# A change to a kernel

A Trainium2 kernel in raw Bass. Each change is traced through the code before it is run; then its result is given, and at the end why.

## The inputs

The reference program's inputs, by name, type and shape:

~~~text
x: float32 [32, 128, 128]
ctx_512: float32 [32, 128, 64]
g_xattn: float32 [1]
g_ffn: float32 [1]
L0_xattn_Wq: float32 [128, 1024]
L0_xattn_Wk: float32 [64, 1024]
L0_xattn_Wv: float32 [64, 1024]
L0_xattn_Wo: float32 [1024, 128]
L0_xattn_bo: float32 [128]
L0_ffn_gate_w: float32 [32, 128]
L0_ffn_gate_bias: float32 [32]
L0_ffn_expert_gate: float32 [32, 64, 128]
L0_ffn_expert_up: float32 [32, 64, 128]
L0_ffn_expert_down: float32 [32, 128, 64]
L0_ffn_shared_gate: float32 [128, 128]
L0_ffn_shared_up: float32 [128, 128]
L0_ffn_shared_down: float32 [128, 128]
~~~

## The kernel

This version passes the check below. Parts that the changes do not touch are left out, as marked.

~~~python
from contextlib import ExitStack
import concourse.bass as bass
from concourse import mybir
F32 = mybir.dt.float32
F32R = mybir.dt.float32r
BF16 = mybir.dt.bfloat16
I32 = mybir.dt.int32
ACT = mybir.ActivationFunctionType
ALU = mybir.AluOpType
AX_X = mybir.AxisListType.X
P = 128
NB = 32
D = 128
HEADS, HD, CD = 16, 64, 64
PAIRS = HEADS // 2
CB = 4
NCH = NB // CB
CT = CB * P
NE, EI = 32, 64
# ... lines 20 to 24 left out
WSTEP = WCOLS // NB
SCALE = float(HD) ** -0.5
# ... lines 27 to 38 left out
SLOTS = 6
# ... lines 40 to 50 left out
LATE = {NB - 2: 3, NB - 1: 12}
NORM_AT = {(8, 1): NB - 1}
def build(nc, x, ctx_nat, ctx_t, g_xattn, g_ffn, wq_t, wk_t, wv_t, wo, bo, router_t, router_bias, experts, out):
    with ExitStack() as stack:
        def sb(name, shape, dt=F32):
            return stack.enter_context(nc.sbuf_tensor(name, shape, dt))
        def sem(name):
            return stack.enter_context(nc.semaphore(name))
        def raw(ap):
            return ap.bitcast(F32)
        def flat(ap, n):
            return ap.rearrange({3: "p a b -> p (a b)", 4: "p a b c -> p (a b c)"}[n])
        x_sb = sb("x_sb", [P, NB, D])
# ... lines 64 to 71 left out
        wq_pair, wk_diag, wv_diag, wo_pair = (
# ... lines 73 to 79 left out
        a_hi = sb("a_hi", [P, PAIRS, P], F32R)
        a_lo = sb("a_lo", [P, PAIRS, P], F32R)
# ... lines 82 to 92 left out
        mean_var = sb("mean_var", [P, 2, NB, 2])
        mean_var_now = sb("mean_var_now", [P, CB, 2])
        ln_small = sb("ln_small", [P, 8, 2 * CB])
        rstd = sb("rstd", [P, 2, NB])
# ... lines 97 to 114 left out
        silu_low, risen = spare[:, 0:CB * NE], spare[:, CB * NE:2 * CB * NE]
        ln_large = spare[:, 0:8 * NB_SEAM].rearrange("p (k n) -> p k n", k=8)
        top_in_group = silu_low.rearrange("p (b g k) -> p b g k", b=CB, g=GROUPS)
        group_score = sb("group_score", [P, CB, GROUPS + 6])
        group_pick = sb("group_pick", [P, CB, 8])
        group_mask = sb("group_mask", [P, CB, GROUPS])
        masked = sb("masked", [P, CB, NE])
        expert_top = sb("expert_top", [P, CB, 8])
        expert_left = sb("expert_left", [P, CB, NE])
        weight = sb("weight", [P, CB, NE])
        weight_inv = sb("weight_inv", [P, CB])
        weight_rows = sb("weight_rows", [NE, CT])
        wbc = sb("wbc", [P, WBC_SLOTS, 2, CT])
        u_raw = (wbc[:, 0:2, :, :], wbc[:, 2:4, :, :], u_even, u_odd)
        rows_dram = nc.dram_tensor("rows_dram", (NCH, NE, CT), F32, kind="Internal").ap()
        inverse_dram = nc.dram_tensor("inverse_dram", (2, 2, 2 * CT), F32, kind="Internal").ap()
        bank = [stack.enter_context(nc.psum_tensor(f"bank{i}", [P, 512], F32)) for i in range(8)]
        scores_ps, ut_ps, small_ps = bank[0:2], bank[6], bank[7]
        st_ps = (bank[2:4], bank[4:6])
        u_ps, sums_ps = bank[3:5], bank[5]
        g_ps = (bank[0], bank[1], bank[6], bank[2])
        fold_ps = (bank[0], bank[2])
        xt_ps = bank[6:8]
        early_ps = ((bank[6:8], bank[4:6]), (bank[0:2], bank[4:6]))
        gate_ps, up_ps, route_ps, y_ps, misc_ps = bank[0:2], bank[2:5], bank[5], bank[6], bank[7]
        last_y_ps, last_out_ps = (y_ps[:, 0:CT // 2], route_ps[:, 0:CT // 2]), (misc_ps, gate_ps[1])
        x_in = [sem(f"x_in{n}") for n in range(NCH)]
        wqk_in = [sem("wqk_in0"), sem("wqk_in1")]
        wvo_in, small_in, router_in = sem("wvo_in"), sem("small_in"), sem("router_in")
        keys_in = [sem(f"keys_in{b}") for b in range(CB)]
        raw_in = [sem(f"raw_in{b}") for b in range(CB)]
        wraw_in = [sem("wraw_in0"), sem("wraw_in1")]
        maxrow_in = [sem("maxrow_in0"), sem("maxrow_in1")]
        result_free = sem("result_free")
        zeroed, const_step, const_ready = sem("zeroed"), sem("const_step"), sem("const_ready")
        neg_zeroed, neg_ready = sem("neg_zeroed"), sem("neg_ready")
        tanh_ready, bo_ready = sem("tanh_ready"), sem("bo_ready")
        fold_done, ahi_ready, alo_ready, c_ready = (
            sem("fold_done"), sem("ahi_ready"), sem("alo_ready"), sem("c_ready"))
        ln_step, xn_ready = [sem("ln_step"), sem("ln2_step")], sem("xn_ready")
        rstd_step, means_kept = [sem("rstd_step"), sem("rstd2_step")], sem("means_kept")
        newton_step = sem("newton_step")
        early_step, root_ready = sem("early_step"), sem("root_ready")
        xt_done, xhi_ready, xlo_ready = sem("xt_done"), sem("xhi_ready"), sem("xlo_ready")
        xt_begun, xhi_begun, xlo_begun = sem("xt_begun"), sem("xhi_begun"), sem("xlo_begun")
        g_done, ghi_ready, glo_ready = sem("g_done"), sem("ghi_ready"), sem("glo_ready")
# ... lines 161 to 189 left out
        def pairs_of(h):
            return slice(4 * h, 4 * h + 4)
        def rows(q):
            return slice(q * HD, q * HD + HD)
# ... lines 194 to 201 left out
        def halved(half):
            return slice(half * CT // 2, (half + 1) * CT // 2)
# ... lines 204 to 212 left out
        def rstd_level(seq, eng, which, n, batches, level):
# ... lines 214 to 219 left out
            if level == 0:
# ... lines 221 to 225 left out
                eng.tensor_scalar(w, variance, EPS, -0.5, ALU.add, ALU.mult).then_inc(stepped, 1)
# ... lines 227 to 230 left out
            elif level == 2:
                seq.wait_ge(stepped, base + 3)
                eng.tensor_scalar(first_guess, bits, GUESS_SCALE, None, ALU.mult).then_inc(stepped, 1)
            else:
                guesses = (first_guess, odd_guess, even_guess, rstd[:, which, batches])
                seq.wait_ge(stepped, base + level + 1)
                if newton_op == 0:
                    ins = eng.tensor_tensor(square, guesses[i], guesses[i], ALU.mult)
                elif newton_op == 1:
                    ins = eng.tensor_tensor(product, square, w, ALU.mult)
                elif eng is nc.vector:
                    ins = eng.scalar_tensor_tensor(guesses[i + 1], product, 1.5, guesses[i], ALU.add, ALU.mult)
                else:
                    eng.tensor_scalar(product, product, 1.5, None, ALU.add).then_inc(newton_step, 1)
                    seq.wait_ge(newton_step, i + 1)
                    ins = eng.tensor_tensor(guesses[i + 1], product, guesses[i], ALU.mult)
                ins.then_inc(stepped, 1)
# ... lines 248 to 251 left out
        def _(sp):
# ... lines 253 to 262 left out
            def load_max_row(t, parity, before):
                wait_first(maxt_ready, t + 1)
                wait_first(st_done, 4 * before + 4)
                for q in range(2):
                    sp.dma_start(raw(max_rows[q * HD:q * HD + 1, parity, :, :]),
                                 raw(max_t[q * PAIRS:(q + 1) * PAIRS, parity, :])).then_inc(maxrow_in[parity], 16)
# ... lines 269 to 284 left out
            def load_x(n):
                tiles = slice(CB * n, CB * n + CB)
                sp.dma_start(x_sb[:, tiles, :], x[:, tiles, :]).then_inc(x_in[n], 16)
            load_x(0)
            for h in range(2):
                sp.dma_start(wq_pair[:, pairs_of(h), :], wq_t[:, pairs_of(h), :]).then_inc(wqk_in[h], 16)
                if h == 0:
                    sp.wait_ge(zeroed, 1)
                for q in range(2):
                    load_diag(wk_diag, wk_t, q, pairs_of(h), wqk_in[h])
            load_raw(0, 0)
            sp.wait_ge(zeroed, 2)
            for q in range(2):
                load_diag(wv_diag, wv_t, q, slice(0, PAIRS), wvo_in)
            sp.dma_start(wo_pair, wo).then_inc(wvo_in, 16)
# ... lines 300 to 318 left out
            def attention(c, first, last):
                for b in range(CB):
                    t = CB * c + b
                    if not (first and b < 2) and not (last and b == CB - 1):
                        spread_inverse(t - 2, b % 2, 1)
                    if not (first and b == 0):
# ... lines 325 to 328 left out
                    if first and b == 0:
# ... lines 330 to 336 left out
                    if not (first and b == 0):
# ... lines 338 to 343 left out
                    if first:
# ... lines 345 to 362 left out
            def load_unit_1():
                wait_first(norm_ready, NB - 2)
# ... lines 365 to 376 left out
            def experts_of(c, first, last):
                for g in range(WBC_SLOTS, WBC_GROUPS):
                    if g == WBC_GROUPS - 1 and not first:
# ... lines 380 to 386 left out
            spread_sums(NB - 1, CB - 1)
# ... lines 388 to 391 left out
            store_inverse(NB - 1, (NB - 1) % 2)
            load_group(0, 2)
            for q in range(2):
                spread_inverse(NB - 1, (NB - 1) % 2, q)
# ... lines 396 to 398 left out
            for i in range(2):
                wait_first(result_ready, NCH + i)
                b = CB * (NCH - 1) + i * CB // 2
                sp.dma_start(out[:, b:b + CB // 2, :],
                             result[:, halved(i)].rearrange("p (b d) -> p b d", b=CB // 2)).then_inc(halves_out[i], 16)
# ... lines 404 to 407 left out
        def _(pool):
            nc.gpsimd.memset(wk_diag, 0.0).then_inc(zeroed, 1)
            nc.gpsimd.memset(wv_diag, 0.0).then_inc(zeroed, 1)
            nc.gpsimd.memset(ones_col[:], 1.0).then_inc(const_step, 1)
            nc.gpsimd.memset(ident[:], 0.0).then_inc(const_step, 1)
            nc.gpsimd.memset(raw(max_rows[:]), 0.0).then_inc(const_ready, 1)
# ... lines 414 to 419 left out
            def split_context(b, t, c):
# ... lines 421 to 423 left out
                nc.gpsimd.tensor_tensor(ctx_hi[:, b, :], ctx_raw[:, b, :], ones_col[:].broadcast_to([P, P]), ALU.mult)\
                    .then_inc(ctxhi_ready, 1)
                pool.wait_ge(ctxhi_ready, t + 1)
                nc.gpsimd.tensor_tensor(ctx_lo[:, b, :], ctx_raw[:, b, :], raw(ctx_hi[:, b, :]), ALU.subtract)\
                    .then_inc(ctx_ready, 1)
            def split_weights(slot, t, nth, contexts):
# ... lines 430 to 432 left out
                nc.gpsimd.tensor_tensor(w_hi[:, cols], w_raw[:, slot, :], ones_col[:].broadcast_to([P, WSTEP]),
                                        ALU.mult).then_inc(wsplit_hi, 1)
                pool.wait_ge(wsplit_hi, t + 1)
                nc.gpsimd.tensor_tensor(w_lo[:, cols], w_raw[:, slot, :], raw(w_hi[:, cols]), ALU.subtract)\
                    .then_inc(wsplit_ready, 1)
            def add_bias(t, c):
                pool.wait_ge(xn_ready, CB * (c + 1))
                tile = x_sb[:, bass.ds(t, 1), :].rearrange("p a d -> p (a d)")
                nc.gpsimd.tensor_tensor(tile, tile, bo_gated[:], ALU.add).then_inc(bias_added, 1)
            for b in range(CB):
                split_context(b, b, 0)
            pool.wait_ge(ctx_ready, CB)
            pool.wait_ge(const_ready, 5)
            def x2t_low(c, parity):
                pool.wait_ge(x2hi_ready, c + 1)
                nc.gpsimd.tensor_tensor(x2t_lo[:, parity, :], x2t[:], raw(x2t_hi[:, parity, :]), ALU.subtract)\
                    .then_inc(x2lo_ready, 1)
            def inverse_root(which, n, batches):
                for level in range(GUESS_LEVELS, RSTD_LEVELS):
                    rstd_level(pool, nc.gpsimd, which, n, batches, level)
            def attention(c, first, last):
                for b in range(CB):
                    t = CB * c + b
                    split_weights(b % 2, t, 2 * c + b // 2, NB if last else t + CB)
# ... lines 457 to 466 stand in the diff
                for u in range(UNITS - 2 if last else UNITS):
                    n = UNITS * c + u
                    pool.wait_ge(hidhi_ready, n + 1)
                    wait(pool, down_done, free_of(SLOTS, c, u))
                    nc.gpsimd.tensor_tensor(hid_lo[:, u % SLOTS, :], hid[:, u % HIDS, :], raw(hid_hi[:, u % SLOTS, :]),
                                            ALU.subtract).then_inc(hidlo_ready, 1)
                    if u == 4 and not last:
                        x2t_low(c + 1, 1 - parity)
            in_all_chunks(experts_low)
        @block.scalar
        def _(act):
            def xt_high(i):
                act.wait_ge(xt_done, i + 1)
                wait(act, g_done, 8 * i)
                nc.scalar.activation(xnt_hi[:], ut_ps[:], ACT.Copy).then_inc(xhi_ready, 1)
            def xt_high_half(half):
                act.wait_ge((xt_begun, xt_done)[half], 1)
                nc.scalar.activation(xnt_hi[:, halved(half)], xt_ps[half][:, halved(half)], ACT.Copy)\
                    .then_inc((xhi_begun, xhi_ready)[half], 1)
            def g_high(g, ring, banks=range(4), ps=g_ps):
                for j in banks:
                    act.wait_ge(g_done, 4 * g + j + 1)
                    wait(act, st_done, 8 * g - 8)
                    nc.scalar.activation(g_hi[:, ring, 2 * j:2 * j + 2, :],
                                         ps[j][:].rearrange("p (h n) -> p h n", h=2), ACT.Copy)\
                        .then_inc(ghi_ready, 1)
            def max_out(t, parity, loads_before):
                act.wait_ge(maxt_done, t + 1)
                wait(act, maxrow_in[parity], 32 * loads_before)
                nc.scalar.activation(max_t[:, parity, :], small_ps[0:HEADS, 0:P], ACT.Copy).then_inc(maxt_ready, 1)
            def u_out(t, slot, h):
                act.wait_ge(u_done, 4 * t + 2 + h)
                if h == 0 and (not isinstance(t, int) or t >= CB):
                    act.wait_ge(norm_ready, t - CB + 1)
                nc.scalar.activation(u_raw[slot][:, 0, h, :], u_ps[h][:], ACT.Copy).then_inc(u_ready, 2 - h)
            def sums_out(t, slot):
                act.wait_ge(u_done, 4 * t + 4)
                nc.scalar.activation(u_raw[slot][:, 1, 0, :], sums_ps[:], ACT.Copy).then_inc(u_ready, 1)
            def x2t_out(c, ps=misc_ps):
                act.wait_ge(xt_done, NCH + c + 1)
                wait(act, x2lo_ready, c)
                nc.scalar.activation(x2t[:], ps[:], ACT.Copy).then_inc(x2t_ready, 1)
            def x2t_high(c, parity):
                act.wait_ge(x2t_ready, c + 1)
                wait(act, up_done, UNITS * (c - 1))
                nc.scalar.activation(x2t_hi[:, parity, :], x2t[:], ACT.Copy).then_inc(x2hi_ready, 1)
            def sigmoid_high(c, ps=route_ps):
                act.wait_ge(logits_done, c + 1)
                nc.scalar.activation(ps[:, 3 * CB * NE:4 * CB * NE], ps[:, 0:CB * NE], ACT.Tanh, scale=0.5).then_inc(sig_ready, 1)
            def sigmoid_low(c, ps=route_ps):
# ... lines 517 to 533 stand in the diff
            act.wait_ge(small_in, 16 * 3)
# ... lines 535 to 543 stand in the diff
                                     early_ps[0][0][i][:].rearrange("p (h n) -> p h n", h=4),
                                     ACT.Copy, scale=tanh_g[:, 0:1]).then_inc(c_ready, 1)
            def exp_of(t, h, q):
                k = 2 * h + q
                act.wait_ge(st_done, 4 * t + k + 1)
                wait(act, u_done, 4 * t)
                nc.scalar.activation(probs_t[:, k, :, :], st_ps[h][q][:].rearrange("p (h n) -> p h n", h=4), ACT.Exp)\
                    .then_inc(exp_ready, 1)
            def attention(c, first, last):
                for b in range(CB):
                    t = CB * c + b
                    exp_of(t, 0, 0)
                    exp_of(t, 0, 1)
                    if first and b == 0:
                        max_out(1, 1, 0)
                    exp_of(t, 1, 0)
                    exp_of(t, 1, 1)
                    if b == 1 and not last:
                        xt_high(c + 1)
# ... lines 563 to 572 left out
                    if b % 2 == 1 and not last:
                        g_high(2 * c + 2 + b // 2, b // 2)
# ... lines 575 to 580 left out
            def weights_out(c, ps=misc_ps):
                act.wait_ge(wt_done, c + 1)
                wait(act, rows_out, 16 * c)
                nc.scalar.activation(weight_rows[:], ps[0:NE, :], ACT.Copy).then_inc(wt_ready, 1)
            in_chunks(act, attention)
            weights_out(0, y_ps)
            def hidden_high(c, u):
                act.wait_ge(hid_ready, UNITS * c + u + 1)
                wait(act, down_done, free_of(SLOTS, c, u))
                nc.scalar.activation(hid_hi[:, u % SLOTS, :], hid[:, u % HIDS, :], ACT.Copy).then_inc(hidhi_ready, 1)
            def y_out(c):
                act.wait_ge(down_done, UNITS * (c + 1))
                nc.scalar.activation(y_t, y_ps[:], ACT.Copy).then_inc(yt_ready, 1)
            def last_y_out(half):
                if half == 0:
# ... lines 596 to 598 left out
                nc.scalar.activation(y_t[:, halved(half)], last_y_ps[half], ACT.Copy).then_inc(yt_ready, 1)
            def experts_of(c, parity, first, last):
                for u in range(UNITS):
# ... lines 602 to 609 left out
                    elif not first:
                        hidden_high(c - 1, UNITS - 2 + u)
                    if u == LAG - 1 and not first:
                        y_out(c - 1)
                    if routed_at(c, u, 0) and not first:
# ... lines 615 to 629 left out
        def _(dve):
# ... lines 631 to 656 left out
            def apply(which, t, batches=range(CB)):
                for b in batches:
                    nc.vector.tensor_scalar(xn[:, b, :], tile_of(t + b),
                                            mean_var[:, which, bass.ds(t + b, 1), 0], rstd[:, which, bass.ds(t + b, 1)],
                                            ALU.subtract, ALU.mult).then_inc(xn_ready, 1)
# ... lines 662 to 669 left out
            def xt_low(i):
                dve.wait_ge(xhi_ready, i + 1)
                nc.vector.tensor_tensor(xnt_lo[:], ut_ps[:], raw(xnt_hi[:]), ALU.subtract).then_inc(xlo_ready, 1)
            def xt_low_half(half):
                dve.wait_ge((xhi_begun, xhi_ready)[half], 1)
                nc.vector.tensor_tensor(xnt_lo[:, halved(half)], xt_ps[half][:, halved(half)], raw(xnt_hi[:, halved(half)]),
                                        ALU.subtract).then_inc((xlo_begun, xlo_ready)[half], 1)
            def g_low(g, ring, banks=range(4), ps=g_ps):
                for j in banks:
                    dve.wait_ge(ghi_ready, 4 * g + j + 1)
                    nc.vector.tensor_tensor(g_lo[:, ring, 2 * j:2 * j + 2, :],
                                            ps[j][:].rearrange("p (h n) -> p h n", h=2),
                                            raw(g_hi[:, ring, 2 * j:2 * j + 2, :]), ALU.subtract)\
                        .then_inc(glo_ready, 1)
            def take_max(t, parity, h, q, ps=scores_ps):
                dve.wait_ge(smax_done, 4 * t + 2 * h + q + 1)
                wait(dve, maxt_done, t - 1)
                first = q * PAIRS + 4 * h
                nc.vector.tensor_reduce(row_max[:, parity, first:first + 4],
# ... lines 689 to 694 left out
            def normalise(t, slot):
# ... lines 696 to 698 left out
                nc.vector.tensor_tensor(u_t[:, slot % 2, :, :].rearrange("p i n -> p (i n)"),
                                        u_raw[slot][:, 0, :, :].rearrange("p h n -> p (h n)"),
                                        inverse_bc.rearrange("p h n -> p (h n)"), ALU.mult).then_inc(norm_ready, 1)
# ... lines 702 to 706 left out
            def step(ins):
                ins.then_inc(route_step, 1)
# ... lines 709 to 727 left out
            def sigmoid_high(c):
# ... lines 729 to 733 left out
                step(nc.vector.tensor_scalar(risen, quarter(3), 0.5, 0.5, ALU.mult, ALU.add))
            def sigmoid_low(c):
                so_far(c)
                step(nc.vector.tensor_tensor(quarter(1), silu_low, quarter(1), ALU.mult))
            def sigmoid_rise(c):
                so_far(c)
                step(nc.vector.tensor_tensor(risen, risen, quarter(1), ALU.subtract))
            def sigmoid_risen(c):
                so_far(c)
                step(nc.vector.scalar_tensor_tensor(risen, quarter(0), -1.0, risen, ALU.is_gt, ALU.mult))
# ... lines 744 to 773 left out
            def mask_experts(c):
                so_far(c)
                step(nc.vector.tensor_tensor(
                    flat(masked[:], 3).rearrange("p (b e) -> p b e", e=GE),
                    quarter(3).rearrange("p (b e) -> p b e", e=GE),
                    flat(group_mask[:], 3).unsqueeze(2).broadcast_to([P, CB * GROUPS, GE]), ALU.mult))
# ... lines 780 to 787 left out
            def picked_scores(c):
                so_far(c)
                step(nc.vector.scalar_tensor_tensor(quarter(0), flat(expert_left[:], 3), PICKED,
                                                    quarter(2), ALU.is_equal, ALU.mult))
# ... lines 792 to 800 left out
            def weights_of(c):
# ... lines 802 to 804 left out
                nc.vector.scalar_tensor_tensor(weight[:], by_tile(quarter(0)), ROUTED_SCALING,
                                               weight_inv[:].unsqueeze(2).broadcast_to([P, CB, NE]),
                                               ALU.mult, ALU.mult).then_inc(weight_ready, 1)
# ... lines 808 to 812 left out
                for level in route_levels[a:b]:
                    level(0)
            nc.vector.memset(c_pair[:, 0:4, :], 0.0).then_inc(warm_ready, 1)
            nc.vector.memset(raw(neg_ones[:]), 0.0).then_inc(neg_zeroed, 1)
            dve.wait_ge(neg_zeroed, 1)
            for q in range(2):
                nc.vector.memset(raw(neg_ones[q * HD:q * HD + 1, :]), -1.0).then_inc(neg_ready, 1)
            chunk_stats(0)
            variance = mean_var[:, 0, 0:CB, 1]
            nc.vector.tensor_scalar(early_v, variance, EPS, None, ALU.add).then_inc(early_step, 1)
            nc.vector.tensor_scalar(early_w, variance, EPS, -0.5, ALU.add, ALU.mult).then_inc(early_step, 1)
            dve.wait_ge(root_ready, 1)
            nc.vector.reciprocal(early_guess, early_root).then_inc(early_step, 1)
            dve.wait_ge(early_step, 3)
            nc.vector.tensor_tensor(early_square, early_guess, early_guess, ALU.mult).then_inc(early_step, 1)
            dve.wait_ge(early_step, 4)
            nc.vector.tensor_tensor(early_product, early_square, early_w, ALU.mult).then_inc(early_step, 1)
            dve.wait_ge(early_step, 5)
            nc.vector.scalar_tensor_tensor(rstd[:, 0, 0:CB], early_product, 1.5, early_guess, ALU.add, ALU.mult)\
# ... lines 832 to 849 stand in the diff
            g_low(1, 1, range(4), bank)
            chunk_stats_begin(1)
            for h in range(2):
                for q in range(2):
                    take_max(1, 1, h, q, early_ps[1][h])
            dve.wait_ge(router_in, 32)
            dve.wait_ge(const_ready, 5)
            chunk_stats_end(1)
            def take_maxima(t, parity, h):
                for q in range(2):
                    take_max(t, parity, h, q)
            def first_attention():
                for b in range(CB):
                    take_maxima(b + 2, b % 2, 0)
                    if b == 0:
                        for level in range(GUESS_LEVELS):
                            rstd_level(dve, nc.vector, 0, 1, slice(CB, 2 * CB), level)
                    else:
                        chunk_stats(STATS_AT[b][0])
                    take_maxima(b + 2, b % 2, 1)
                    if b == 0:
                        for level in range(GUESS_LEVELS, RSTD_LEVELS):
                            rstd_level(dve, nc.vector, 0, 1, slice(CB, 2 * CB), level)
# ... lines 873 to 876 left out
                    if b == CB - 1:
                        residual(0)
                        chunk_stats(STATS_AT[b][1])
                        for level in range(GUESS_LEVELS):
                            rstd_level(dve, nc.vector, 0, 2, slice(2 * CB, NB), level)
# ... lines 882 to 885 left out
                    if b % 2 == 1:
                        g_low(2 + b // 2, b // 2)
                    if b == 1:
                        chunk_stats(STATS_AT[1][2])
            def last_attention():
                for b in range(CB):
                    t = NB - CB + b
# ... lines 893 to 895 left out
                    if b == 0:
                        for level in range(GUESS_LEVELS):
                            rstd_level(dve, nc.vector, 1, 0, slice(0, NB_SEAM), level)
                    if b < 2:
                        take_maxima(t + 2, b, 1)
                    if b == 0:
                        for level in range(GUESS_LEVELS, RSTD_LEVELS):
                            rstd_level(dve, nc.vector, 1, 0, slice(0, NB_SEAM), level)
# ... lines 904 to 933 left out
            def steady_attention(c):
                for b in range(CB):
# ... lines 936 to 949 left out
                    if b % 2 == 1:
                        g_low(2 * c + 2 + b // 2, b // 2)
# ... lines 952 to 955 left out
            residual(NB - 3)
            normalise(NB - 2, CB - 2)
            invert(NB - 1, (NB - 1) % 2)
            def levels_at(c, parity, u, place, first, last):
                if first:
# ... lines 961 to 963 left out
                if first and place == 1:
# ... lines 965 to 967 left out
                if c == 1 and place == 1:
                    if u == 1:
                        for b in range(CB):
                            batch_stats(NB - CB + b, b)
                    if u == 2:
                        for b in range(CB):
                            batch_mean(NB - CB + b, b)
                        keep_means(NB - CB)
                    if 3 <= u < 3 + RSTD_LEVELS:
                        rstd_level(dve, nc.vector, 1, 1, slice(NB_SEAM, NB), u - 3)
# ... lines 978 to 983 left out
            def result_of(c, half=None):
                cols, batches = slice(0, CT), slice(CB * c, CB * c + CB)
                if half is not None:
                    cols, batches = halved(half), slice(CB * c + half * CB // 2, CB * c + (half + 1) * CB // 2)
                dve.wait_ge(y_done, c + 1 + (half or 0))
                dve.wait_ge(result_free, 16 * c + 16)
                nc.vector.scalar_tensor_tensor(
                    result[:, cols], (misc_ps if half is None else last_out_ps[half])[:, cols], tanh_g[:, 1:2],
                    x_sb[:, batches, :].rearrange("p b d -> p (b d)"), ALU.mult, ALU.add)\
                    .then_inc(result_ready, 1)
            def gate_up(c, u):
# ... lines 995 to 997 left out
                if u == 0:
                    wait(dve, hidlo_ready, free_of(HIDS, c, u))
                    nc.vector.tensor_tensor(hid[:, u % HIDS, :], silu_g[:, u % 2, :], up_ps[u % UPS][:], ALU.mult)\
                        .then_inc(hid_ready, 1)
                else:
                    nc.vector.tensor_tensor(up_ps[u % UPS][:], silu_g[:, u % 2, :], up_ps[u % UPS][:], ALU.mult)\
                        .then_inc(gated_ready, 1)
            def weigh_hidden(c, u):
# ... lines 1006 to 1012 left out
                nc.vector.tensor_tensor(hid[:, u % HIDS, :], up_ps[u % UPS][:], wbc[:, group % WBC_SLOTS, i, :],
                                        ALU.mult).then_inc(hid_ready, 1)
            def experts_of(c, parity, first, last):
                for u in range(UNITS):
                    if u == 0:
                        if not first:
                            weigh_hidden(c - 1, UNITS - 1)
                    gate_up(c, u)
                    levels_at(c, parity, u, 0, first, last)
                    if u > 1:
                        weigh_hidden(c, u - 1)
                    levels_at(c, parity, u, 1, first, last)
                    if u == X2_AT and c + 2 < NCH:
                        ln2_apply(c + 2, CB * (c + 2))
                    if u == 6 and not first:
# ... lines 1028 to 1030 left out
            for u in (UNITS - 2, UNITS - 1):
                dve.wait_ge(hidhi_ready, UNITS * (NCH - 1) + u + 1)
                nc.vector.tensor_tensor(hid_lo[:, u % SLOTS, :], hid[:, u % HIDS, :], raw(hid_hi[:, u % SLOTS, :]),
                                        ALU.subtract).then_inc(last_lo_ready, 1)
# ... lines 1035 to 1037 left out
        def _(pe):
            def split_product(ps, w, x, start=True, stop=True):
                (wh, wl), (xh, xl) = w, x
                nc.tensor.matmul(ps, wh, xh, start=start, stop=False)
                nc.tensor.matmul(ps, wl, xh, start=False, stop=False)
                return nc.tensor.matmul(ps, wh, xl, start=False, stop=stop)
            def transpose_norm(n, ps):
                pe.wait_ge(xn_ready, CB * n + CB)
                for i in range(CB):
                    ins = nc.tensor.transpose(ps[:, i * P:(i + 1) * P], xn[:, i, :], ident[:])
                ins.then_inc(xt_done, 1)
            def transpose_half(half):
                pe.wait_ge(xn_ready, 2 * half + 2)
                for i in range(2 * half, 2 * half + 2):
                    ins = nc.tensor.transpose(xt_ps[half][:, i * P:(i + 1) * P], xn[:, i, :], ident[:])
                ins.then_inc((xt_begun, xt_done)[half], 1)
            def g_project(ring, chunk, bank_free, banks=range(4), ps=bank):
                if bank_free is None:
                    pe.wait_ge(xlo_begun, 1)
                else:
                    pe.wait_ge(xlo_ready, chunk + 1)
                for j in banks:
# ... lines 1060 to 1067 stand in the diff
                        ins = split_product(ps[j][:, i * 2 * P:(i + 1) * 2 * P],
                                            (a_hi[:, p, :], a_lo[:, p, :]), (xnt_hi[:, cols], xnt_lo[:, cols]))
                    ins.then_inc(g_done, 1)
            def max_scores(t, b, nth, h, ps=scores_ps):
                pe.wait_ge(ghi_ready, 4 * nth + 2 * h + 2)
                if ps is scores_ps:
                    if b % 2 == 0 and h == 0:
                        pe.wait_ge(glo_ready, 4 * nth + 2)
                    wait(pe, max_ready, 4 * t - 2 if h == 0 and isinstance(t, int) and t == 2 else 4 * t + 2 * h)
                pe.wait_ge(ctx_ready, t + 1)
                cols = slice((b % 2) * P, (b % 2 + 1) * P)
                for i in range(4):
                    for q in range(2):
                        ins = nc.tensor.matmul(ps[q][:, i * P:(i + 1) * P],
                                               g_hi[rows(q), (b // 2) % 2, 4 * h + i, cols], ctx_hi[rows(q), b % CB, :],
                                               start=True, stop=True)
                        if i == 3:
                            ins.then_inc(smax_done, 1)
            def transpose_max(t, parity):
# ... lines 1087 to 1090 left out
            def scores(t, b, nth, h, loads, projections):
                if h == 0:
                    pe.wait_ge(maxrow_in[b % 2], 32 * loads)
                    pe.wait_ge(glo_ready, 4 * (nth if projections is None else projections - 1) + 4)
                wait(pe, u_ready, 4 * t + 2 * h - 2)
                cols = slice((b % 2) * P, (b % 2 + 1) * P)
# ... lines 1097 to 1108 left out
            def weigh(t, b, h, loads):
# ... lines 1110 to 1112 left out
                for q in range(2):
                    ins = nc.tensor.matmul(u_ps[h][rows(q), :], ctx_keys[:, b, :],
                                           probs_t[:, 2 * h + q, :, :].rearrange("p i n -> p (i n)"),
                                           start=True, stop=True)
                ins.then_inc(u_done, 2 - h)
            def sum_up():
                for q in range(2):
                    for h in range(2):
                        strip = slice((2 * q + h) * P // 4, (2 * q + h + 1) * P // 4)
                        ins = nc.tensor.matmul(sums_ps[strip, :], ones_sum[:],
                                               probs_t[:, 2 * h + q, :, :].rearrange("p i n -> p (i n)"),
                                               start=True, stop=True)
                ins.then_inc(u_done, 1)
            def route(c, ps):
                pe.wait_ge(x2t_ready, c + 1)
                for i in range(CB):
                    ins = nc.tensor.matmul(ps[:, i * NE:(i + 1) * NE], x2t[:, i * P:(i + 1) * P], router_w[:],
                                           start=True, stop=True)
                ins.then_inc(logits_done, 1)
            def transpose_weights(c, ps):
                pe.wait_ge(weight_ready, c + 1)
                for i in range(CB):
                    ins = nc.tensor.transpose(ps[0:NE, i * P:(i + 1) * P], weight[:, i, :], ident[:])
                ins.then_inc(wt_done, 1)
            def project_out(t, parity, maxima, ps=small_ps[:, D:2 * D]):
                pe.wait_ge(norm_ready, t + 1)
                pe.wait_ge(maxt_ready, maxima)
                for p in range(PAIRS):
                    ins = nc.tensor.matmul(ps, u_t[:, parity, p, :], c_pair[:, p, :], start=p == 0, stop=p == PAIRS - 1)
                ins.then_inc(attn_done, 1)
            def fold(left, right, i, ps):
                for j in range(4):
                    p = 4 * i + j
                    ins = nc.tensor.matmul(ps[:, j * P:(j + 1) * P], left[:, p, :], right[:, p, :], start=True, stop=True)
                ins.then_inc(fold_done, 1)
            def keep_busy(products, weights, ps):
                for _ in range(products):
                    nc.tensor.matmul(ps[:], weights[:, 0, :], weights[:, 0:4, :], start=True, stop=True)
            pe.wait_ge(warm_ready, 1)
            keep_busy(WARM_UP, c_pair, small_ps)
            pe.wait_ge(wqk_in[0], 16 * 3)
            fold(wq_pair, wk_diag, 0, fold_ps[0])
            pe.wait_ge(const_ready, 5)
# ... lines 1156 to 1169 stand in the diff
            fold(wv_diag, wo_pair, 1, early_ps[0][0][1])
            pe.wait_ge(glo_ready, 4 + 2)
            max_scores(1, 1, 0, 0, early_ps[1][0])
            max_scores(1, 1, 0, 1, early_ps[1][1])
            def attention(c, first, last):
                for b in range(CB):
                    t = CB * c + b
                    nth = 2 * c + b // 2
                    projections = {0: 2 * c + 2, 2: None if last else 2 * c + 3}.get(b)
                    if first and b == 0:
                        scores(0, 0, 0, 0, 1, projections)
                        max_scores(2, 2, 1, 0)
                        pe.wait_ge(c_ready, 2)
                        transpose_max(1, 1)
                        scores(0, 0, 0, 1, 1, None)
                        max_scores(2, 2, 1, 1)
                    else:
                        if not (last and b >= 2):
                            max_scores(t + 2, b + 2, nth + 1, 0)
                        scores(t, b, nth, 0, nth + 1, projections)
                        scores(t, b, nth, 1, nth + 1, None)
                        if not (last and b >= 2):
                            max_scores(t + 2, b + 2, nth + 1, 1)
                    if b == 1:
                        transpose_norm(c + 1, ut_ps)
                    if last and b == CB - 1:
                        pe.wait_ge(max_ready, 4 * NB)
                        transpose_norm(c + 2, scores_ps[1])
                        pe.wait_ge(x2_ready, t - 3)
                    if not (first and b < 3):
                        project_out(t - 3, (b + 1) % 2, t + 1 if last and b == CB - 1 else t + 2)
                    weigh(t, b, 0, c + 1)
                    if not (last and b >= 2):
                        transpose_max(t + 2, b % 2)
                    if last and b == 1:
                        route(0, ut_ps)
                    if b % 2 == 1 and not last:
                        g_project(b // 2, c + 1, ((max_ready, 4 * (t + 2) + 3), (exp_ready, 4 * t + 1)), range(4), g_ps)
                    weigh(t, b, 1, c + 1)
                    sum_up()
            pe.wait_ge(neg_ready, 2)
            in_chunks(pe, attention)
# ... lines 1212 to 1218 stand in the diff
            x2_halves = [(x2t_hi[:, i, :], x2t_lo[:, i, :]) for i in range(2)]
            def down(c, u):
                n = UNITS * c + u
                if n >= UNITS * NCH - 2:
                    pe.wait_ge(last_lo_ready, n - (UNITS * NCH - 3))
                else:
                    pe.wait_ge(hidlo_ready, n + 1)
                if u == 0:
                    wait(pe, yt_ready, c)
                halves_of = [(slice(0, CT), y_ps[:])]
                if c == NCH - 1:
                    halves_of = [(halved(i), last_y_ps[i]) for i in range(2)]
                for i, (cols, ps) in enumerate(halves_of):
                    ins = split_product(ps, weight_halves(2, u), (hid_hi[:, u % SLOTS, cols], hid_lo[:, u % SLOTS, cols]),
                                        start=u == 0, stop=u == UNITS - 1)
                    if n == UNITS * NCH - 1 and i == 0:
                        ins.then_inc(last_half_done, 1)
                ins.then_inc(down_done, 1)
            def transpose_y(c, half=None):
                pe.wait_ge(yt_ready, c + 1 + (half or 0))
                ps = misc_ps if half is None else last_out_ps[half]
                for i in range(CB) if half is None else range(half * CB // 2, (half + 1) * CB // 2):
                    ins = nc.tensor.transpose(ps[:, i * P:(i + 1) * P], y_t[:, i * P:(i + 1) * P], ident[:])
                ins.then_inc(y_done, 1)
            def experts_of(c, parity, first, last):
                for u in range(UNITS):
                    if u == 0:
# ... lines 1246 to 1251 stand in the diff
                    split_product(up_ps[u % UPS][:], weight_halves(1, u), x2_halves[parity]).then_inc(up_done, 1)
                    if first and u == LAG:
                        pe.wait_ge(wt_ready, 1)
                    if u >= LAG:
                        if not (last and u >= UNITS + LAG - LAST_LAG):
                            down(c, u - LAG)
                    elif not first:
                        down(c - 1, UNITS - LAG + u)
                    if u == 0 and first:
                        pe.wait_ge(x2t_ready, 2)
                    for t, at in LATE.items():
                        if first and u == at - 1:
                            pe.wait_ge(x2_ready, t)
                            project_out(t, t % 2, NB, misc_ps[:, 0:D])
                    if u == UNITS - 1 and c + 2 < NCH:
                        pe.wait_ge(wt_ready, c + 2)
                        transpose_norm(NCH + c + 2, misc_ps)
                    if routed_at(c, u, 1):
                        pe.wait_ge(weight_ready, c + 1)
                        if first:
                            pe.wait_ge(u_ready, 4 * NB)
                        route(c + 1, route_ps)
                    if u == 5 and not first:
# ... lines 1275 to 1279 left out
                    if u == WEIGHTS_AT and not last:
                        if first:
                            pe.wait_ge(x2_ready, NB)
# ... lines 1283 to 1285 left out
            pe.wait_ge(wsplit_ready, NB)
# ... lines 1287 to 1291 left out
def kernel(x, ctx_512, g_xattn, g_ffn, L0_xattn_Wq, L0_xattn_Wk, L0_xattn_Wv, L0_xattn_Wo, L0_xattn_bo,
# ... lines 1293 to 1308 left out
    arrays = {
        "x": lay(np.asarray(x).transpose(1, 0, 2)), "ctx_nat": lay(ctx.transpose(1, 0, 2)), "ctx_t": lay(np.tile(ctx.reshape(NB * P, CD).T, (2, 1))),
# ... lines 1311 to 1316 left out
    ins = [nc.dram_tensor(n, a.shape, F32, kind="ExternalInput").ap() for n, a in arrays.items()]
    out = nc.dram_tensor("out", (P, NB, D), F32, kind="ExternalOutput").ap()
    build(nc, *ins, out)
    r = run_bass_kernel_spmd(nc, [arrays], core_ids=[0])
    return lay(np.asarray(r.results[0]["out"]).transpose(1, 0, 2))
~~~

## The check

Each version is built for the chip and then run in the instruction-level simulator with its race detector on. The run must end, and the outputs must be finite and agree with the reference within bounds. A version can fail by a data race, a semaphore race, a deadlock, NaN or inf, wrong values, a read of memory that it has not written, or a refusal by the build. The simulator fills memory that was never written with NaN and refuses most reads of bytes that still belong to an earlier tile.

## Change 1, to the kernel above

~~~diff
--- before.py
+++ after.py
@@ -457,10 +457,10 @@
                     add_bias(t, c)
                     if last and b == 2:
                         x2t_low(0, 0)
+                    if first and b == CB - 1:
+                        inverse_root(0, 2, slice(2 * CB, NB))
                     if not last:
                         split_context(b, t + CB, c + 1)
-                if first:
-                    inverse_root(0, 2, slice(2 * CB, NB))
             pool.wait_ge(bo_ready, 1)
             in_chunks(pool, attention)
             def experts_low(c, parity, first, last):
@@ -517,17 +517,18 @@
                 act.wait_ge(route_step, steps_before(c) + 1)
                 nc.scalar.activation(silu_low, ps[:, CB * NE:2 * CB * NE], ACT.Silu if c > 0 else ACT.Exp)\
                     .then_inc(sig_ready, 1)
-            def a_high(i):
-                act.wait_ge(fold_done, i + 1)
-                half = slice(4 * i, 4 * i + 4)
-                nc.scalar.activation(a_hi[:, half, :], fold_ps[i][:].rearrange("p (h n) -> p h n", h=4), ACT.Copy,
+            def a_high(j):
+                act.wait_ge(fold_done, j // 2 + 1)
+                nc.scalar.activation(a_hi[:, 2 * j:2 * j + 2, :],
+                                     fold_ps[j // 2][:, halved(j % 2)].rearrange("p (h n) -> p h n", h=2), ACT.Copy,
                                      scale=SCALE).then_inc(ahi_ready, 1)
             act.wait_ge(early_step, 1)
             nc.scalar.activation(early_root, early_v, ACT.Sqrt).then_inc(root_ready, 1)
             nc.scalar.activation(tanh_g[:], early_v[:, 0:2], ACT.Tanh)
             a_high(0)
             xt_high_half(0)
-            a_high(1)
+            for j in range(1, 4):
+                a_high(j)
             g_high(0, 0, range(2), bank)
             xt_high_half(1)
             g_high(0, 0, range(2, 4), bank)
@@ -535,9 +536,9 @@
             nc.scalar.activation(tanh_g[:], gates[:], ACT.Tanh).then_inc(tanh_ready, 1)
             act.wait_ge(tanh_ready, 1)
             nc.scalar.activation(bo_gated[:], bo_bc[:], ACT.Copy, scale=tanh_g[:, 0:1]).then_inc(bo_ready, 1)
-            g_high(1, 1, range(3), bank)
+            g_high(1, 1, range(2), bank)
             max_out(0, 0, 0)
-            g_high(1, 1, range(3, 4), bank)
+            g_high(1, 1, range(2, 4), bank)
             for i in range(2):
                 act.wait_ge(fold_done, i + 3)
                 nc.scalar.activation(c_pair[:, 4 * i:4 * i + 4, :],
@@ -832,18 +833,20 @@
                 .then_inc(rstd_step[0], RSTD_STEPS)
             dve.wait_ge(rstd_step[0], RSTD_STEPS)
             apply(0, 0, range(2))
-            def a_low(i):
-                dve.wait_ge(ahi_ready, i + 1)
-                half = slice(4 * i, 4 * i + 4)
-                nc.vector.scalar_tensor_tensor(a_lo[:, half, :], fold_ps[i][:].rearrange("p (h n) -> p h n", h=4), SCALE,
-                                               raw(a_hi[:, half, :]), ALU.mult, ALU.subtract).then_inc(alo_ready, 1)
+            def a_low(j):
+                dve.wait_ge(ahi_ready, j + 1)
+                nc.vector.scalar_tensor_tensor(a_lo[:, 2 * j:2 * j + 2, :],
+                                               fold_ps[j // 2][:, halved(j % 2)].rearrange("p (h n) -> p h n", h=2), SCALE,
+                                               raw(a_hi[:, 2 * j:2 * j + 2, :]), ALU.mult, ALU.subtract)\
+                    .then_inc(alo_ready, 1)
             a_low(0)
             xt_low_half(0)
+            for j in range(1, 4):
+                a_low(j)
             apply(0, 0, range(2, 4))
-            a_low(1)
-            g_low(0, 0, range(2), bank)
+            g_low(0, 0, range(1), bank)
             xt_low_half(1)
-            g_low(0, 0, range(2, 4), bank)
+            g_low(0, 0, range(1, 4), bank)
             for h in range(2):
                 for q in range(2):
                     take_max(0, 0, h, q, early_ps[0][h])
@@ -1060,8 +1063,7 @@
                     if bank_free is not None:
                         s, value = bank_free[j // 2]
                         wait(pe, s, value + j % 2)
-                    if j % 2 == 0:
-                        pe.wait_ge(alo_ready, j // 2 + 1)
+                    pe.wait_ge(alo_ready, j + 1)
                     for i in range(2):
                         p = 2 * j + i
                         cols = slice(ring * 2 * P, (ring + 1) * 2 * P)
@@ -1156,14 +1158,15 @@
             transpose_half(0)
             pe.wait_ge(wqk_in[1], 16 * 3)
             fold(wq_pair, wk_diag, 1, fold_ps[1])
-            g_project(0, 0, None, range(2))
+            g_project(0, 0, None, range(3))
             transpose_half(1)
-            g_project(0, 0, None, range(2, 4))
+            g_project(0, 0, None, range(3, 4))
             pe.wait_ge(xlo_ready, 1)
             max_scores(0, 0, 0, 0, early_ps[0][0])
             max_scores(0, 0, 0, 1, early_ps[0][1])
-            g_project(1, 0, ((glo_ready, 1), (glo_ready, 3)))
+            g_project(1, 0, ((glo_ready, 1), (glo_ready, 3)), range(3))
             transpose_max(0, 0)
+            g_project(1, 0, ((glo_ready, 1), (glo_ready, 3)), range(3, 4))
             pe.wait_ge(wvo_in, 16 * 3)
             fold(wv_diag, wo_pair, 0, early_ps[0][0][0])
             pe.wait_ge(maxt_ready, 1)
@@ -1212,7 +1215,6 @@
             pe.wait_ge(u_ready, 4 * NB - 2)
             pe.wait_ge(x2_ready, NB - 3)
             project_out(NB - 3, (NB - 3) % 2, NB)
-            transpose_weights(0, y_ps)
             def weight_halves(kind, u):
                 cols = slice(kind * FW + u * P, kind * FW + (u + 1) * P)
                 return w_hi[:, cols], w_lo[:, cols]
@@ -1246,6 +1248,8 @@
                         pe.wait_ge(x2lo_ready, c + 1)
                     wait(pe, silu_ready, free_of(2, c, u))
                     split_product(gate_ps[u % 2][:], weight_halves(0, u), x2_halves[parity]).then_inc(gate_done, 1)
+                    if first and u == 0:
+                        transpose_weights(0, y_ps)
                     if first and u == 2:
                         pe.wait_ge(u_ready, 4 * NB)
                     wait(pe, hid_ready, free_of(UPS, c, u))
~~~

### Trace

1. The diff, hunk by hunk.
 - Pool `attention`: `inverse_root(0, 2, ...)` moves inside the last trip of `b`, ahead of `split_context(3, 7, 1)`; touches `rstd_step[0]`, `newton_step`, `ctx_hi`, `ctx_lo`.
 - ACT `a_high`: two calls over four pairs become four calls over two pairs; reads half a bank of `fold_ps`, writes `a_hi`, increments `ahi_ready` four times.
 - ACT `g_high(1, 1, ...)`: split at 2 instead of 3 around `max_out(0, 0, 0)`.
 - DVE `a_low`: four calls, `alo_ready` counts to 4; `xt_low_half(0)` after the first; `g_low(0, ...)` split at 1.
 - PE `g_project`: waits `alo_ready >= j + 1` for every `j`.
 - PE start: `g_project` ranges 3+1 instead of 2+2; the second group is split around `transpose_max(0, 0)`.
 - PE: `transpose_weights(0, y_ps)` moves to after gate unit 0 of the first expert chunk.

2. Shapes of the split halves. `halved(0)` is `slice(0, 256)` and `halved(1)` is `slice(256, 512)`, as `CT` is 512. For j = 0 to 3 the views are `fold_ps[j // 2][:, halved(j % 2)]`, rearranged to [128, 2, 128], against `a_hi[:, 2j:2j+2, :]`, also [128, 2, 128]. `fold` writes pair `4 * i + j` at columns `j*P`, so pairs 2 and 3 lie at columns 256 to 511 of fold bank 0. Values and shapes agree. `a_high(0)` and `a_high(1)` need `fold_done` 1, the others 2; the fold fires one increment per four pairs. This closes.

3. Do the operands of each projection exist? `g_project` with j uses `p = 2 * j + i`, that is pairs 2j and 2j+1, written by `a_high(j)` and `a_low(j)`. `alo_ready >= j + 1` covers both, because `a_low(j)` itself waited for `ahi_ready >= j + 1`. With ring 0 the columns are 0 to 255 of `xnt_hi` and `xnt_lo`, and `pe.wait_ge(xlo_begun, 1)` covers those. The operand side closes.

4. What about the output of each projection? The default is `ps=bank`, so j = 0 writes `ps[j][:, i * 2 * P:(i + 1) * 2 * P]` for i = 0, 1: columns 0 to 255 and then 256 to 511 of `bank[0]`. The fold banks are `fold_ps = (bank[0], bank[2])`. So projection 0 overwrites the whole of fold bank 0, including pairs 2 and 3, which `a_high(1)` and `a_low(1)` still have to read.
 Before the change, `alo_ready >= 1` at j = 0 meant that one `a_low(0)` had read all 512 columns. Now it means that only columns 0 to 255 have been read. Is there another wait that covers the second half?

5. PE waits between fold 0 and the j = 0 write: `const_ready >= 5`, `xn_ready >= 2` in `transpose_half(0)`, `wqk_in[1]` for the second fold, `xlo_begun >= 1`, `alo_ready >= 1`; `bank_free` is `None`, so that branch gives nothing. Who fires them?
 - `alo_ready` = 1: `a_low(0)`.
 - `xlo_begun` = 1: `xt_low_half(0)`, queued on DVE after `a_low(0)` and before `for j in range(1, 4): a_low(j)`. Its own wait is `xhi_begun >= 1`, from `xt_high_half(0)`, which ACT issues before `a_high(1)`.
 Neither implies `a_high(1)` nor `a_low(1)`. Both of those come later in their queues than every event PE waits for.

6. Unordered accesses, then. ACT `a_high(1)` reads `bank[0]` columns 256 to 511; DVE `a_low(1)` reads the same after `ahi_ready >= 2`; PE's projection 0 writes them after `xlo_begun` 1. Do the readers wait for PE? `a_high(1)` waits only `fold_done >= 1` and `a_low(1)` only `ahi_ready >= 2`. Nothing orders either pair in either direction. The readers also share the bank and partitions with the i = 0 write, and the Trainium skill (PSUM) says that two engines on one bank and quadrant at once raise a collision even at disjoint columns. The start time helps it along: DVE must finish `xt_low_half(0)` before PE passes, and then `a_low(1)` and projection 0 become ready almost together.

7. Does the same hold at j = 2? It writes all of `bank[2]`, which is `fold_ps[1]`, after `alo_ready >= 3`; `a_low(3)` still reads columns 256 to 511 of it. `a_low(3)` signals only `alo_ready` 4. The same fault occurs a second time. At j = 1 and j = 3 the banks are 1 and 3, which hold no fold result.

8. The remaining start-up order: could it deadlock first? `transpose_half(1)` needs `xn_ready` 4, from `apply(0, 0, range(2, 4))` after `a_low(3)`, which needs fold 1 only; PE issued that already. Projections 1 and 2 need `alo_ready` 2 and 3. ACT's `g_high(0, 0, range(2))` needs `g_done` 2, both before the transpose. DVE's `g_low(0, 0, range(1))` needs `ghi_ready` 1, then `xt_low_half(1)` needs `xhi_ready`, fired by ACT after those two. No cycle.

9. Second group: PE writes banks 0 to 2 after `glo_ready` 1, 2 and 3, then `transpose_max(0, 0)`, then bank 3 after `glo_ready` 4. ACT takes g banks 0 and 1 (`g_done` 5, 6), then `max_out` (`maxt_done` 1), then banks 2 and 3. PE reaches `transpose_max` without needing `ghi_ready` from group 1 in the printed lines; its own body is left out. No cycle shows.

10. Pool: `inverse_root(0, 2, ...)` waits for DVE's guess levels at b = 3, which follow `residual(0)`. That residual depends on `project_out(0, ...)` at t = 3, ahead of which PE's queue needs contexts up to t = 5. `split_context(3, 7, 1)` supplies context 7, first needed by `max_scores` at t = 5. The move delays it but shows no cycle.

11. `transpose_weights(0, y_ps)` now follows the gate product into `gate_ps[0]`, bank 0, while `y_ps` is bank 6. ACT's `weights_out(0, y_ps)` waits `wt_done >= 1`. The gate's printed waits are `x2lo_ready` and an early `silu_ready` level; the former comes from Pool's `x2t_low(0, 0)` in the last attention, not from ACT's expert loop. The first `down` into `y_ps` still waits `wt_ready >= 1`. No fault shows here.

12. Weighing. The race on `bank[0]` between PE's projection 0 and the readers `a_high(1)` and `a_low(1)` is reached at start-up and has no ordering on any schedule; `bank[2]` repeats it. Pairs 2 and 3 of A could also turn wrong, but the detector meets the overlapping, unordered accesses first. The forecast is a data race on PSUM.

Verdict before the run: it fails with a data race (chance of passing: 3 in 100).

### Result

The version failed with a data race.

~~~text
PsumBankConflict: PSUM bank conflict (core 0): DVE READ(bank0) and the earlier Activation READ(bank0) both use PSUM bank 0, partitions 0-31, and nothing orders them: the earlier instruction is Activation instruction #5 and engine DVE is only synchronized with Activation instructions through #3.
Prior Instruction I-1564 : ACT Activation wait:S[fold_done]>=1 out=[dt.float32r@a_hi_set+256:[[1024, 128], [1, 256]]] in=[dt.float32@bank0_set+256:[[512, 128], [1, 256]], 0, 0.125, 0] func=ActivationFunctionType.Copy  update:S[ahi_ready]++1
Current Instruction I-2976 : DVE TensorScalarPtr wait:S[ahi_ready]>=1 out=[dt.float32r@a_lo_set:[[1024, 128], [1, 256]]] in=[dt.float32@bank0_set:[[512, 128], [1, 256]], 0.125, dt.float32@a_hi_set:[[1024, 128], [1, 256]]] op0=AluOpType.mult reverse0=False op1=AluOpType.subtract reverse1=False apply_transpose=False is_tensor_scalar_addr=False is_scalar_tensor_tensor=True is_tensor_tensor_scan=False negate_second_output=False  update:S[alo_ready]++1
~~~

## Trying a fix

The message names two PSUM reads. DVE's I-2976 is `a_low(0)`, on bank 0 columns 0 to 255 after `ahi_ready>=1`. Activation #5, I-1564, is `a_high(1)`, on bank 0 from column 256. ACT issues Sqrt, Tanh, `a_high(0)`, `xt_high_half(0)`, `a_high(1)`, so `ahi_ready` 1 vouches only through #3. The split `a_high(j)` over one `fold_ps` bank set this off; fold bank 2 repeats it. Step 6 found the related race of projection 0 against these readers, and step 7 its repeat. A repair must order or separate all of these. Later waits would give up the per-quarter handover. Folding quarter j into `bank[j]` instead keeps it: readers of different quarters use different banks, and projection j overwrites only the quarter that `alo_ready >= j + 1` releases.

~~~diff
--- before.py
+++ after.py
@@ -134,5 +134,5 @@
         u_ps, sums_ps = bank[3:5], bank[5]
         g_ps = (bank[0], bank[1], bank[6], bank[2])
-        fold_ps = (bank[0], bank[2])
+        fold_ps = (bank[0:2], bank[2:4])
         xt_ps = bank[6:8]
         early_ps = ((bank[6:8], bank[4:6]), (bank[0:2], bank[4:6]))
@@ -521,5 +521,5 @@
                 act.wait_ge(fold_done, j // 2 + 1)
                 nc.scalar.activation(a_hi[:, 2 * j:2 * j + 2, :],
-                                     fold_ps[j // 2][:, halved(j % 2)].rearrange("p (h n) -> p h n", h=2), ACT.Copy,
+                                     bank[j][:, halved(j % 2)].rearrange("p (h n) -> p h n", h=2), ACT.Copy,
                                      scale=SCALE).then_inc(ahi_ready, 1)
             act.wait_ge(early_step, 1)
@@ -837,5 +837,5 @@
                 dve.wait_ge(ahi_ready, j + 1)
                 nc.vector.scalar_tensor_tensor(a_lo[:, 2 * j:2 * j + 2, :],
-                                               fold_ps[j // 2][:, halved(j % 2)].rearrange("p (h n) -> p h n", h=2), SCALE,
+                                               bank[j][:, halved(j % 2)].rearrange("p (h n) -> p h n", h=2), SCALE,
                                                raw(a_hi[:, 2 * j:2 * j + 2, :]), ALU.mult, ALU.subtract)\
                     .then_inc(alo_ready, 1)
@@ -1146,5 +1146,6 @@
                 for j in range(4):
                     p = 4 * i + j
-                    ins = nc.tensor.matmul(ps[:, j * P:(j + 1) * P], left[:, p, :], right[:, p, :], start=True, stop=True)
+                    ins = nc.tensor.matmul(ps[j // 2][:, j * P:(j + 1) * P], left[:, p, :], right[:, p, :],
+                                           start=True, stop=True)
                 ins.then_inc(fold_done, 1)
             def keep_busy(products, weights, ps):
@@ -1169,7 +1170,7 @@
             g_project(1, 0, ((glo_ready, 1), (glo_ready, 3)), range(3, 4))
             pe.wait_ge(wvo_in, 16 * 3)
-            fold(wv_diag, wo_pair, 0, early_ps[0][0][0])
+            fold(wv_diag, wo_pair, 0, (early_ps[0][0][0], early_ps[0][0][0]))
             pe.wait_ge(maxt_ready, 1)
-            fold(wv_diag, wo_pair, 1, early_ps[0][0][1])
+            fold(wv_diag, wo_pair, 1, (early_ps[0][0][1], early_ps[0][0][1]))
             pe.wait_ge(glo_ready, 4 + 2)
             max_scores(1, 1, 0, 0, early_ps[1][0])
~~~

Each A quarter now has its own bank, read by ACT, then by DVE, then overwritten by PE under `alo_ready >= j + 1`. Banks 1 and 3 have no earlier printed user, and no count changes. The C folds stay in banks 6 and 7. The risk is a second fault in the moved Pool root, the split around `transpose_max`, or the late `transpose_weights`, whose neighbours are partly left out; steps 8 to 11 found none, so passing is likelier than not. Chance of passing: 80 in 100.

The patched version passed the check.

The pass shows, in the simulator, that no bank conflict or other fault that the check reports remains; the patched version was not run on a chip. The patch cures the fault by separation, adds no wait and keeps the four-piece handover. It gives up only that banks 1 and 3 stay free during the folds. Waiting in `a_low` and `g_project` for both pieces of a bank is another place to mend. No run tested the other hunks alone.

## Why change 1 failed

The checker's rule, from the message, is bank and partitions, not columns, and reads count. Before the change, one `a_high(0)` read the whole bank and `a_low(0)` waited for it; `a_high(1)` read the other bank. A chip would be harmed if the two overlap: the Trainium skill (PSUM) reports ScalarE-read against VectorE-read raising `PSUM_COLLISION`, at disjoint columns too, with readers mostly getting wrong data.

The trace in hindsight. The forecast of a data race on PSUM was right, but the pair reported, two reads, is one that the trace never named. Step 6 decided it: it found that half-bank pieces leave bank 0 unordered, and cited the collision rule at disjoint columns, but applied it only to PE's write against the readers, not to `a_high(1)` against `a_low(0)`. The write over unread pairs in steps 4 to 7 follows from the printed waits, but no run reported it; the patched version removes it too, since all fold columns of bank j are read before `alo_ready` j + 1.

Step 12's "the detector meets the overlapping, unordered accesses first" is false: the conflict reported first was between two reads of disjoint columns. Step 9's "without needing `ghi_ready`" and steps 10 and 11 rest partly on left-out lines. The message does not settle their deadlock doubts; the patched version's pass, with those orders unchanged, does for the simulator.

To carry over. When one instruction over a PSUM bank is split into pieces handed between ScalarE and VectorE, check each piece on one engine against every piece on the other in that bank and 32-partition quadrant, reads against reads included, and check when the bank's next writer is released.
